# A change to a kernel

A Trainium2 kernel in raw Bass. Each change is traced through the code before it is run; then its result is given, and at the end why.

## The inputs

The reference program's inputs, by name, type and shape:

~~~text
x: float32 [128, 64, 128]
ctx_1024: float32 [128, 64, 128]
mask_BxS2_bf1: bool [128, 64]
L0_xattn_W_q: float32 [128, 128]
L0_xattn_b_q: float32 [128]
L0_xattn_W_k: float32 [128, 128]
L0_xattn_b_k: float32 [128]
L0_xattn_W_v: float32 [128, 128]
L0_xattn_b_v: float32 [128]
L0_xattn_W_o: float32 [128, 128]
L0_xattn_b_o: float32 [128]
L0_ffn_ln_w: float32 [128]
L0_ffn_ln_b: float32 [128]
L0_ffn_router_w: float32 [128, 8]
L0_ffn_gate_w: float32 [8, 128, 256]
L0_ffn_up_w: float32 [8, 128, 256]
L0_ffn_down_w: float32 [8, 256, 128]
L0_ffn_sh_gate: float32 [128, 256]
L0_ffn_sh_up: float32 [128, 256]
L0_ffn_sh_down: float32 [256, 128]
L1_xattn_Wq: float32 [128, 128]
L1_xattn_bq: float32 [128]
L1_xattn_Wkv: float32 [128, 256]
L1_xattn_bkv: float32 [256]
L1_xattn_Wo: float32 [128, 128]
L1_xattn_bo: float32 [128]
L1_ffn_W1: float32 [512, 128]
L1_ffn_b1: float32 [512]
L1_ffn_W2: float32 [128, 512]
L1_ffn_b2: float32 [128]
L2_xattn_Wq: float32 [128, 128]
L2_xattn_bq: float32 [128]
L2_xattn_Wk: float32 [128, 128]
L2_xattn_bk: float32 [128]
L2_xattn_Wv: float32 [128, 128]
L2_xattn_bv: float32 [128]
L2_ffn_rhs: float32 [128, 128]
L3_xattn_Wq: float32 [128, 128]
L3_xattn_bq: float32 [128]
L3_xattn_Wkv: float32 [128, 256]
L3_xattn_bkv: float32 [256]
L3_xattn_Wo: float32 [128, 128]
L3_xattn_bo: float32 [128]
L3_ffn_w_gate: int32 [384, 128]
L3_ffn_w_up: int32 [384, 128]
L3_ffn_w_down: int32 [128, 384]
~~~

## The kernel

This version passes the check below. Parts that the changes do not touch are left out, as marked.

~~~python
import math
from contextlib import ExitStack
import numpy as np
import concourse.bass as bass
from concourse import mybir
# ... lines 6 to 11 stand in the diff
P = 128
TOKENS = 128 * 64
TILES = TOKENS // P
SEQ = 64
LANES = 4
ROUNDS = TILES // LANES
HEADS, HD = 16, 8
EPS = 1e-5
# ... lines 20 to 25 stand in the diff
LOGISTIC, LOGISTIC_STEPS = 3.9, 10
STOP = 8
class Steps:
    def __init__(self, sem, base, names, ahead, rounds):
        self.sem, self.base, self.names, self.ahead, self.rounds = sem, base, names, ahead, rounds
    def at(self, i, name):
        if name in self.ahead:
            if isinstance(i, int) and i == 0:
                return self.base + self.ahead.index(name) + 1
            round_before = len(self.names)
            return i * len(self.names) + (self.base + len(self.ahead) + self.names.index(name) + 1 - round_before)
        left_out = 0
        if isinstance(i, int) and i == self.rounds - 1:
            left_out = sum(n in self.ahead for n in self.names[:self.names.index(name)])
# ... lines 40 to 46 stand in the diff
        sem = lambda name: ctx.enter_context(nc.semaphore(name))
        x = sb("x", [P, TILES, P])
        stats = sb("stats", [P, TILES, 6])
        mean = sb("mean", [P, TILES])
        agg = sb("agg", [P, 4, TILES])
        rstd = sb("rstd", [P, TILES])
        vpe = sb("vpe", [P, TILES])
        minus_half = sb("minus_half", [P, TILES])
        half = sb("half", [P, TILES])
        ident = sb("ident", [P, P])
# ... lines 57 to 61 left out
        def part(width):
            where[0] += width
            return area[:, where[0] - width:where[0]]
# ... lines 65 to 68 left out
        gate_up = part(EXPERTS * 2 * FFN0).rearrange("p (e n) -> p e n", e=EXPERTS)
        down0 = part(2 * EXPERTS * P).rearrange("p (c n) -> p c n", c=2)
        shared_gu = part(2 * FFN0)
        shared_dn = part(2 * P).rearrange("p (c n) -> p c n", c=2)
        router = part(EXPERTS)
        ln_w = part(P)
        ln_b = part(P)
        rank = part(EXPERTS)
        rstd2 = part(TILES)
        key_mask = part(TILES * SEQ // 4).bitcast(U8).rearrange("p (t k) -> p t k", k=SEQ)
        am = [part(SEQ // 2).bitcast(BF16) for _ in range(LANES)]
# ... lines 80 to 90 stand in the diff
        att[3] = attention_weights()
        f_wq = part(P)
# ... lines 93 to 128 left out
        ones = sb("ones", [P, P])
        magic = sb("magic", [P, 1])
        scratch = sb("scratch", [P, 1])
# ... lines 132 to 138 left out
        EARLY = 2
        end = [TOKENS * FFN1 // P]
        def lane(name, shape):
# ... lines 142 to 144 left out
            for l in range(EARLY, LANES):
                end[0] -= width
                flat = area[0:shape[0], end[0]:end[0] + width]
                if len(shape) > 2:
                    names = "abc"[:len(shape) - 1]
                    flat = flat.rearrange(f"p ({' '.join(names)}) -> p {' '.join(names)}", **dict(zip(names, shape[1:])))
                rest.append(flat)
            return first + rest
        xn = lane("xn", [P, P])
# ... lines 154 to 159 left out
        mx = lane("mx", [P, 16])
        prob = lane("prob", [P, 16, SEQ])
        probT = lane("probT", [P, 8, P])
        rc = lane("rc", [P, 8, 2])
        fx = lane("fx", [P, 16])
# ... lines 165 to 170 stand in the diff
        ps_s = [pb(f"ps{l}", [P, 1024]) for l in range(LANES)]
        ps_a = [p_[:, 0:512] for p_ in ps_s]
        ps_b = [p_[:, 512:1024] for p_ in ps_s]
        wide_a = [ps_s[WIDE + l][:, 0:512] for l in range(WIDE)]
        wide_b = [ps_s[WIDE + l][:, 512:1024] for l in range(WIDE)]
        loaded = {n: sem(f"loaded_{n}") for n in ("x", "const", "att0", "att1", "att3", "ffn0", "ffn1", "late")}
        ctx_in = [sem(f"ctx_in{l}") for l in range(LANES)]
        dve_sem = [sem(f"dve_done{l}") for l in range(LANES)]
        act_sem = [sem(f"act_done{l}") for l in range(LANES)]
# ... lines 180 to 185 stand in the diff
        stored = sem("stored")
        x_tiles = dram["x"].rearrange("(t p) d -> p t d", p=P)
        ctx_tiles = dram["ctx_1024"].rearrange("(t p) d -> t p d", p=P)
        out_tiles = out.rearrange("(t p) d -> p t d", p=P)
        layers = {}
        base = [dict(dve=0, act=0, pe=0, pool=0, ctx=0) for _ in range(LANES)]
        def declare(key, rounds, dve=(), act=(), pe=(), pool=(), context=False, lanes=LANES, ahead={}):
            lay = dict(rounds=rounds, lanes=lanes, ctx=base[0]["ctx"])
            for n, names, sems in (("dve", dve, dve_sem), ("act", act, act_sem), ("pe", pe, pe_sem), ("pool", pool, pool_sem)):
                lay[n] = [Steps(sems[l], base[l][n], names, ahead.get(n, []), rounds) for l in range(lanes)]
                for l in range(lanes):
                    base[l][n] += rounds * len(names)
            for l in range(lanes):
                base[l]["ctx"] += 16 * rounds if context else 0
            layers[key] = lay
        def attention_layer(L):
            masked = L == 0
            declare(f"att{L}", ROUNDS, context=True,
                    dve=["mx", "sub"] + ["fx"] * masked + ["xn"] + ["fs"] * masked + ["rc", "o", "fin", "st"] + ["am"] * masked + ["v"],
                    act=["exp", "probT", "oT", "xc", "k", "q"],
                    pe=["s", "probT", "pv", "T", "oT", "y", "qk", "v"],
                    pool=["bo"] + ["zero"] * masked + ["kx"],
# ... lines 208 to 215 stand in the diff
        declare("ffn1b", QROUNDS, lanes=WIDE, dve=["hc", "hb", "yb", "fin", "st"], act=["hr"], pe=["y"])
        declare("freq", ROUNDS, context=True, dve=["xs", "q", "kb", "p", "pm", "ps", "pz", "vb", "r", "rm", "rs", "rz", "fin", "st"],
                act=["xf", "cf", "qk", "g", "gT"], pe=["dft", "pq", "pk", "pv", "qk", "g", "gT", "y"])
# ... lines 219 to 226 stand in the diff
        act_chain = sem("act_chain")
        to_pe = sem("column_ready")
        from_pe = sem("column_turned")
        norm_ready = sem("norm_ready")
        hidden_scaled = sem("hidden_scaled")
# ... lines 232 to 236 left out
        def _(sp):
# ... lines 238 to 244 left out
            def weights(L):
# ... lines 246 to 248 left out
                for n in ("bv", "bo"):
                    sp.dma_start(w[n], dram[f"a{L}_{n}"].to_broadcast([P, P])).then_inc(loaded[f"att{L}"], 16)
                if L == 0:
                    keys = dram["mask_BxS2_bf1"].rearrange("o (t b k) -> o b t k", b=2, k=SEQ)
                    for b in range(2):
# ... lines 254 to 261 stand in the diff
                sp.dma_start(where_, dram[n]).then_inc(loaded["ffn1"], 16)
            sp.dma_start(b2[:], dram["b2"].to_broadcast([P, P])).then_inc(loaded["ffn1"], 16)
            def ctx_loads(key):
# ... lines 265 to 276 left out
                else:
                    for l in range(LANES):
                        load(0, l, "T")
# ... lines 280 to 286 stand in the diff
                for l in range(WIDE):
                    sp.wait_ge(dve_sem[l], layers["ffn1b"]["dve"][l].end())
                for n, where_ in LATE:
                    sp.dma_start(where_, dram[n]).then_inc(loaded["late"], 16)
# ... lines 291 to 294 left out
            last = layers[ORDER[STOP - 1]]
            for l in range(last["lanes"]):
# ... lines 297 to 303 stand in the diff
            fill_count = [0]
            def fill(fills):
                for where_, value in fills:
                    if fill_count[0]:
                        pool.wait_ge(filled, fill_count[0])
                    nc.gpsimd.memset(where_, value).then_inc(filled, 1)
                    fill_count[0] += 1
            def lane_fills(lanes):
# ... lines 312 to 318 stand in the diff
            pool.wait_ge(filled, fill_count[0])
            deviations(0)
            def attention(L):
# ... lines 322 to 330 left out
                def body(i, more):
                    for l in range(LANES):
                        t = i * LANES + l
                        pool.wait_ge(dve_sem[l], lay["dve"][l].at(i, "mx"))
                        nc.gpsimd.tensor_tensor(x[:, t, :], x[:, t, :], w["bo"], ALU.add).then_inc(pool_sem[l], 1)
                    if L == 0:
                        for l in range(LANES):
                            pool.wait_ge(act_sem[l], lay["act"][l].at(i, "exp"))
                            nc.gpsimd.nop(nofuse=True)
                            nc.gpsimd.tensor_scalar(prob[l][:, :, 32:64], prob[l][:, :, 32:64], half_pad[:, 1:2], None, ALU.mult).then_inc(pool_sem[l], 1)
                    if more:
                        spread(i + 1)
# ... lines 343 to 347 left out
            if STOP >= 2:
                deviations(1)
                chain = [0]
                def step(ins):
                    chain[0] += 1
                    ins.then_inc(pool_chain, 1)
                    pool.wait_ge(pool_chain, chain[0])
                pool.wait_ge(rstd_ready, 2)
                step(nc.gpsimd.tensor_tensor(rstd2, rstd[:], rstd[:], ALU.mult))
# ... lines 357 to 362 stand in the diff
            if STOP >= 4:
                deviations(3)
# ... lines 365 to 368 left out
                    pool.wait_ge(dve_sem[l], layers["ffn1b"]["dve"][l].end())
# ... lines 370 to 376 left out
                    pool.wait_ge(dve_sem[l], layers["ffn1b"]["dve"][l].end())
# ... lines 378 to 384 left out
        def _(act):
            def attention(L):
# ... lines 387 to 404 left out
                def body(i, more):
                    pe = [lambda n, l=l: act.wait_ge(pe_sem[l], lay["pe"][l].at(i, n)) for l in range(LANES)]
                    for l in range(LANES):
                        act.wait_ge(dve_sem[l], lay["dve"][l].at(i, "sub"))
                        nc.scalar.activation(prob[l][:], prob[l][:], ACT.Exp).then_inc(act_sem[l], 1)
                    for l in range(LANES):
                        pe[l]("probT")
                        nc.scalar.copy(probT[l][:], ps_s[l][:]).then_inc(act_sem[l], 1)
                    for l in range(LANES):
                        pe[l]("oT")
                        nc.scalar.copy(oT[l][:], ps_a[l][:, 384:512]).then_inc(act_sem[l], 1)
                    if more:
                        inputs(i + 1)
                inputs(0)
                with nc.scalar.Fori(0, ROUNDS - 1) as i:
                    body(i, True)
                body(ROUNDS - 1, False)
# ... lines 422 to 457 stand in the diff
                        for c, bank in enumerate((ps_s[l][:, 0:512], ps_s[l][:, 512:1024], wide_b[l][:], wide_a[l][:])):
                            act.wait_ge(pe_sem[l], lay["pe"][l].at(i, f"m{c}"))
                            nc.scalar.activation(hidden[:, i * WIDE + l, c * 512:c * 512 + 512], bank, ACT.Gelu,
                                                 bias=b1[:, c:c + 1], scale=qs[:, 8:9]).then_inc(act_sem[l], 1)
# ... lines 462 to 467 left out
            if STOP >= 5:
# ... lines 469 to 472 left out
                with nc.scalar.Fori(0, ROUNDS) as i:
# ... lines 474 to 481 left out
                    for l in range(LANES):
                        pe[l]("g")
                        nc.scalar.copy(fl[l]["g"], ps_b[l][:, 0:128]).then_inc(act_sem[l], 1)
                    for l in range(LANES):
# ... lines 486 to 496 stand in the diff
                    for l in range(WIDE):
                        pe[l]("xnT")
                        nc.scalar.copy(ff[l]["xnT"], wide_b[l][:, 0:256]).then_inc(act_sem[l], 1)
# ... lines 500 to 504 left out
                        nc.scalar.activation(ff[l]["silu"][:, 512:768], wide_a[l][:, 0:256], ACT.Silu).then_inc(act_sem[l], 1)
        @block.tensor
        def _(te):
            te.wait_ge(loaded["const"], 16 * 6)
            te.wait_ge(filled, FILLS)
            def attention(L):
# ... lines 511 to 514 left out
                def inputs(i):
                    for l in range(LANES):
                        te.wait_ge(dve_sem[l], lay["dve"][l].at(i, "xn"))
                        nc.tensor.transpose(ps_b[l][:, 0:128], xn[l][:], ident[:])
                        te.wait_ge(ctx_in[l], i * 16 + (lay["ctx"] + 16))
                        nc.tensor.transpose(ps_b[l][:, 128:256], cx[l][:], ident[:]).then_inc(pe_sem[l], 1)
# ... lines 521 to 572 left out
                with nc.tensor.Fori(0, ROUNDS - 1) as i:
                    body(i, True)
# ... lines 575 to 619 stand in the diff
                te.wait_ge(to_pe, n + 1)
                nc.tensor.transpose(ps_a[0][0:columns, 0:128], gcol[:, 0:columns], ident[:]).then_inc(from_pe, 1)
                te.wait_ge(to_pe, n + 2)
                nc.tensor.matmul(ps_b[0][:, 0:columns], ones[0:columns, :], gdiag[0:columns, 0:columns], start=True, stop=True).then_inc(from_pe, 1)
# ... lines 624 to 715 left out
                            mm = nc.tensor.transpose(wide_b[l][:, k * 128:k * 128 + 128], ff[l]["xn"][:, k * 128:k * 128 + 128], ident[:])
# ... lines 717 to 728 left out
                                mm = nc.tensor.matmul(wide_b[l][:, k * 128:k * 128 + 128], ff[l]["hT"][:, c * 256 + k * 128:c * 256 + k * 128 + 128],
                                                      dw[:, c, :], start=(c == 0), stop=(c == 2))
                        mm.then_inc(pe_sem[l], 1)
        @block.vector
        def _(dve):
            count = [0]
            def step(ins):
                count[0] += 1
                ins.then_inc(dve_chain, 1)
                dve.wait_ge(dve_chain, count[0])
            TT, TS, STT = nc.vector.tensor_tensor, nc.vector.tensor_scalar, nc.vector.scalar_tensor_tensor
# ... lines 740 to 748 left out
            def finished(key):
                for l in range(layers[key]["lanes"]):
                    dve.wait_ge(dve_sem[l], layers[key]["dve"][l].end())
# ... lines 752 to 829 left out
            attention(0, 1)
# ... lines 831 to 903 stand in the diff
                dve.wait_ge(from_pe, n + 1)
                step(nc.vector.tensor_reduce(grow[0:columns], ps_a[0][0:columns, 0:128], AX.X, ALU.max))
                TS(gdiag[0:columns, 0:columns], ident[0:columns, 0:columns], grow[0:columns], None, ALU.mult).then_inc(to_pe, 1)
# ... lines 907 to 1151 left out
                        TT(ff[l]["hT"][:, 512:768], ff[l]["silu"][:, 512:768], wide_a[l][:, 256:512], ALU.mult).then_inc(dve_sem[l], 1)
# ... lines 1153 to 1168 left out
    both = filt[:FREQ].copy()
# ... lines 1170 to 1183 left out
    return dict(c_dft=twice(forward), c_idft=twice(inverse), c_unit=np.ascontiguousarray(units.transpose(1, 0, 2)),
                c_wave=np.tile(1.0 + 0.1 * wave, 2).astype(np.float32).reshape(P, 1))
def kernel(**inputs):
# ... lines 1187 to 1218 left out
    r = _np.arange(128)
    d["c_ident"] = _np.eye(128, dtype=_np.float32)
# ... lines 1221 to 1226 stand in the diff
    arrays, dram = {}, {}
    for n, v in d.items():
        v = _np.ascontiguousarray(v)
# ... lines 1230 to 1235 stand in the diff
~~~

## The check

Each version is built for the chip and then run in the instruction-level simulator with its race detector on. The run must end, and the outputs must be finite and agree with the reference within bounds. A version can fail by a data race, a semaphore race, a deadlock, NaN or inf, wrong values, a read of memory that it has not written, or a refusal by the build. The simulator fills memory that was never written with NaN and refuses most reads of bytes that still belong to an earlier tile.

## Change 1, to the kernel above

~~~diff
--- before.py
+++ after.py
@@ -6,6 +6,7 @@
 F32 = mybir.dt.float32
 BF16 = mybir.dt.bfloat16
 U8 = mybir.dt.uint8
+I32 = mybir.dt.int32
 ALU = mybir.AluOpType
 ACT = mybir.ActivationFunctionType
 AX = mybir.AxisListType
@@ -20,6 +21,8 @@
 MASKED = 1e30
 MAGIC = 1.5 * 2 ** 23
 EXPERTS, FFN0, FFN1, FFN3 = 8, 256, 512, 384
+SLOT_ROUNDS = -(-(TILES + EXPERTS - 1) // LANES)
+SLOTS = SLOT_ROUNDS * LANES
 GROUP = 4
 WIDE = 2
 FREQ = SEQ // 2 + 1
@@ -40,7 +43,7 @@
         return i * len(self.names) + (self.base + len(self.ahead) + self.names.index(name) + 1 - left_out)
     def end(self):
         return self.base + self.rounds * len(self.names)
-def build_program(nc, dram, out):
+def build_program(nc, dram, out, rows_in, rows_out):
     with ExitStack() as ctx:
         sb = lambda name, shape, dt=F32: ctx.enter_context(nc.sbuf_tensor(name, shape, dt))
         pb = lambda name, shape: ctx.enter_context(nc.psum_tensor(name, shape, F32))
@@ -80,11 +83,21 @@
         minus_masked = part(P // 2).bitcast(BF16)
         w_raw = part(2 * FFN1).rearrange("p (k n) -> p k n", k=2)
         w_rnd = part(FFN1)
-        moe = []
-        for l in range(LANES):
-            moe.append(dict(nrm=part(P), nT=part(P), mx=part(1), eq=part(EXPERTS), pick=part(1), one=part(EXPERTS),
-                            th=part(1), w=part(EXPERTS), silu=part(2 * FFN0), h=part(2 * FFN0),
-                            hT=part(2 * FFN0), acc=part(P), red=part(P)))
+        xw = part(TILES * P).rearrange("p (t d) -> p t d", d=P)
+        per_expert = lambda: part(TILES * EXPERTS).rearrange("p (t e) -> p t e", e=EXPERTS)
+        logits, one, before, scan = per_expert(), per_expert(), per_expert(), [per_expert(), per_expert()]
+        earlier = part(P)
+        best, pick, score, slot = part(TILES), part(TILES), part(TILES), part(TILES)
+        slot_i = part(TILES).bitcast(I32)
+        first = part(EXPERTS + 1)
+        used = part(EXPERTS)
+        slot_tile = part(SLOTS)
+        owner = part(SLOTS)
+        owner_i = part(SLOTS).bitcast(I32)
+        rstd_one = part(TILES)
+        mean_rstd = part(TILES)
+        column = [part(1).bitcast(I32) for _ in range(LANES)]
+        zeros = part(P)
         reach = [where[0]]
         hidden = area[:].rearrange("p (g n) -> p g n", n=GROUP * FFN1)
         where[0] = 0
@@ -165,6 +178,11 @@
         o = lane("o", [P, 8, 2, 8])
         oT = lane("oT", [P, P])
         assert max(reach) <= end[0]
+        moe, exp = [], []
+        for l in range(LANES):
+            cuts = lambda flat: dict(t=flat[:, 0:128], tT=flat[:, 128:256], silu=flat[:, 256:512], h=flat[:, 512:768], hT=flat[:, 768:1024])
+            moe.append(cuts(prob[l][:].rearrange("p g k -> p (g k)")))
+            exp.append(cuts(probT[l][:].rearrange("p c k -> p (c k)")))
         kx = [probT[l] for l in range(LANES)]
         xqT = [xc[l][:, 1:3, :].rearrange("p b k -> p (b k)").bitcast(BF16) for l in range(WIDE)]
         hq = [prob[l][:].rearrange("p g k -> p (g k)").bitcast(BF16) for l in range(WIDE)]
@@ -180,6 +198,19 @@
         pe_sem = [sem(f"pe_done{l}") for l in range(LANES)]
         pool_sem = [sem(f"pool_done{l}") for l in range(LANES)]
         filled = sem("filled")
+        scattered = [sem(f"scattered{l}") for l in range(LANES)]
+        slots_in = [sem(f"slots_in{l}") for l in range(LANES)]
+        slots_out = [sem(f"slots_out{l}") for l in range(LANES)]
+        gathered = [sem(f"gathered{l}") for l in range(LANES)]
+        tokens_normed = sem("tokens_normed")
+        tokens_weighted = sem("tokens_weighted")
+        tokens_shifted = sem("tokens_shifted")
+        best_ready = sem("best_ready")
+        tanh_ready = sem("tanh_ready")
+        score_ready = sem("score_ready")
+        one_ready = sem("one_ready")
+        counted = sem("counted")
+        slots_ready = sem("slots_ready")
         x_stats = sem("x_stats")
         rstd_ready = sem("rstd_ready")
         vpe_ready = sem("vpe_ready")
@@ -208,8 +239,11 @@
                     ahead=dict(dve=["xn"] + ["am"] * masked + ["v"], act=["xc", "k", "q"], pe=["T", "qk", "v"], pool=["kx"]))
         QROUNDS = TILES // GROUP // WIDE
         attention_layer(0)
-        declare("ffn0", ROUNDS, dve=["xn", "nrm", "nw", "nb", "mx", "eq", "pick", "one", "th", "w", "xw", "sh", "h", "acc", "acc2", "sel", "red", "fin", "st"],
-                act=["nT", "tanh", "ssilu", "xwT", "silu", "hT"], pe=["nT", "lg", "sh", "xwT", "gu", "hT", "sdn", "dn"])
+        declare("ffn0a", ROUNDS, dve=["sh", "acc", "acc2"], act=["lg", "ssilu", "hT", "in", "nT"], pe=["lg", "sh", "hT", "sdn", "nT"],
+                ahead=dict(act=["in", "nT"], pe=["nT"]))
+        declare("ffn0s", ROUNDS, act=["sc"], pool=["col"], ahead=dict(act=["sc"], pool=["col"]))
+        declare("ffn0b", SLOT_ROUNDS, dve=["h"], act=["silu", "hT", "o", "xT"], pe=["gu", "hT", "dn", "T"], ahead=dict(act=["xT"], pe=["T"]))
+        declare("ffn0c", ROUNDS, dve=["fin", "st"], pool=["col"], ahead=dict(pool=["col"]))
         attention_layer(1)
         declare("ffn1a", QROUNDS, lanes=WIDE, dve=["xs", "xn", "xr", "xc", "xT", "hmx", "hmn"], act=["g0", "g1", "g2", "g3"],
                 pe=["xT", "m0", "m1", "m2", "m3"])
@@ -219,8 +253,8 @@
         declare("ffn2", QROUNDS, lanes=WIDE, dve=["xs", "xn", "amax", "ls", "ls2", "inv", "y", "yr", "yc", "yT", "a", "b", "fin", "st"], pe=["yT", "mm"])
         attention_layer(3)
         declare("ffn3", TILES // 2 // WIDE, lanes=WIDE, dve=["xn", "h0", "h1", "fin"], act=["xnT", "s0", "s1"], pe=["xnT", "gu0", "gu1", "y"])
-        ORDER = ["att0", "ffn0", "att1", "ffn1b", "freq", "ffn2", "att3", "ffn3"]
-        FILLS = 4 * LANES + 4
+        ORDER = ["att0", "ffn0c", "att1", "ffn1b", "freq", "ffn2", "att3", "ffn3"]
+        FILLS = 4 * LANES + 5
         LATE_FILLS = FILLS + 4 * (LANES - EARLY)
         dve_chain = sem("dve_chain")
         pool_chain = sem("pool_chain")
@@ -254,8 +288,9 @@
                         sp.dma_start(key_mask[64 * b:64 * b + 64], keys[:, b].to_broadcast([SEQ, TILES, SEQ])).then_inc(loaded["const"], 16)
                     for n, where_ in (("gate_up", gate_up), ("down0", down0), ("shared_gu", shared_gu), ("shared_dn", shared_dn), ("router", router)):
                         sp.dma_start(where_, dram[n]).then_inc(loaded["ffn0"], 16)
-                    for n, where_ in (("ln_w", ln_w), ("ln_b", ln_b), ("c_rank", rank)):
+                    for n, where_ in (("ln_w", ln_w), ("ln_b", ln_b), ("c_rank", rank), ("c_slot_tile", slot_tile)):
                         sp.dma_start(where_, dram[n].to_broadcast([P, where_.shape[1]])).then_inc(loaded["ffn0"], 16)
+                    sp.dma_start(earlier, dram["c_earlier"]).then_inc(loaded["ffn0"], 16)
             weights(0)
             weights(1)
             for n, where_ in (("w12", w_raw), ("b1", b1[:])):
@@ -280,7 +315,32 @@
                     with nc.sync.Fori(0, ROUNDS - 2) as i:
                         for l in range(LANES):
                             load(i + 1, l, "T")
+            sp.wait_ge(filled, FILLS)
+            to_slots = rows_in.rearrange("(l k p) d -> l p k d", l=LANES, p=P)
+            for l in range(LANES):
+                sp.dma_start(to_slots[l], zeros.unsqueeze(1).to_broadcast([P, SLOT_ROUNDS, P])).then_inc(slots_out[l], 16)
             ctx_loads("att0")
+            if STOP >= 2:
+                lay = layers["ffn0b"]
+                in_tiles, out_tiles_ = rows_in.rearrange("(k p) d -> k p d", p=P), rows_out.rearrange("(k p) d -> k p d", p=P)
+                for l in range(LANES):
+                    sp.wait_ge(scattered[l], 16 * ROUNDS)
+                def load_slots(i):
+                    for l in range(LANES):
+                        if not (isinstance(i, int) and i == 0):
+                            sp.wait_ge(pe_sem[l], lay["pe"][l].at(i - 1, "T"))
+                        sp.dma_start(exp[l]["t"], in_tiles[i * LANES + l]).then_inc(slots_in[l], 16)
+                def store_slots(i):
+                    for l in range(LANES):
+                        sp.wait_ge(act_sem[l], lay["act"][l].at(i, "o"))
+                        sp.dma_start(out_tiles_[i * LANES + l], moe[l]["t"]).then_inc(slots_out[l], 16)
+                load_slots(0)
+                load_slots(1)
+                with nc.sync.Fori(0, SLOT_ROUNDS - 2) as i:
+                    store_slots(i)
+                    load_slots(i + 2)
+                store_slots(SLOT_ROUNDS - 2)
+                store_slots(SLOT_ROUNDS - 1)
             if STOP >= 3:
                 ctx_loads("att1")
             if STOP >= 5:
@@ -297,7 +357,7 @@
                 sp.wait_ge(dve_sem[l], last["dve"][l].end())
             sp.dma_start(out_tiles, x[:]).then_inc(stored, 16)
             sp.wait_ge(stored, 16)
-            for n, count in (("att1", 8), ("ffn0", 8), ("ffn1", 3)):
+            for n, count in (("att1", 8), ("ffn0", 10), ("ffn1", 3)):
                 sp.wait_ge(loaded[n], 16 * count)
         @block.gpsimd
         def _(pool):
@@ -312,7 +372,7 @@
                 for l in lanes:
                     fill([(vflat[l][:], 0.0), (qb[l][:], 0.0), (vbd[l][0:64, :, 32:33], 1.0), (vbd[l][64:128, :, 33:34], 1.0)])
             lane_fills(range(LANES))
-            fill([(minus_half[:], -0.5), (ones[:], 1.0), (magic[:], MAGIC), (half[:], 0.5)])
+            fill([(minus_half[:], -0.5), (ones[:], 1.0), (magic[:], MAGIC), (half[:], 0.5), (zeros, 0.0)])
             def deviations(n):
                 pool.wait_ge(vpe_ready, n + 1)
                 nc.gpsimd.tensor_tensor(rstd[:], vpe[:], minus_half[:], ALU.pow).then_inc(rstd_ready, 1)
@@ -357,6 +417,49 @@
                 step(nc.gpsimd.tensor_scalar(rstd2, rstd2, -EPS, 1.0 + EPS, ALU.mult, ALU.add))
                 step(nc.gpsimd.tensor_tensor(rstd2, rstd2, minus_half[:], ALU.pow))
                 nc.gpsimd.tensor_tensor(rstd2, rstd2, rstd[:], ALU.mult).then_inc(rstd_ready, 1)
+                pool.wait_ge(loaded["ffn0"], 16 * 10)
+                with nc.gpsimd.Fori(0, ROUNDS) as i:
+                    four = xw[:, bass.ds(i * LANES, LANES), :]
+                    pool.wait_ge(tokens_normed, i * LANES + LANES)
+                    nc.gpsimd.nop(nofuse=True)
+                    nc.gpsimd.tensor_tensor(four, four, ln_w.unsqueeze(1).to_broadcast([P, LANES, P]), ALU.mult).then_inc(tokens_weighted, 1)
+                    pool.wait_ge(tokens_weighted, i + 1)
+                    nc.gpsimd.nop(nofuse=True)
+                    nc.gpsimd.tensor_tensor(four, four, ln_b.unsqueeze(1).to_broadcast([P, LANES, P]), ALU.add).then_inc(tokens_shifted, 1)
+                pool.wait_ge(slots_ready, 1)
+                for l in range(LANES):
+                    pool.wait_ge(slots_out[l], 16)
+                def column_of(lay, i):
+                    for l in range(LANES):
+                        nc.gpsimd.tensor_copy(column[l], slot_i[:, bass.ds(i * LANES + l, 1)]).then_inc(pool_sem[l], 1)
+                def scatter(i):
+                    lay = layers["ffn0s"]
+                    column_of(lay, i)
+                    for l in range(LANES):
+                        pool.wait_ge(pool_sem[l], lay["pool"][l].at(i, "col"))
+                        pool.wait_ge(act_sem[l], lay["act"][l].at(i, "sc"))
+                        nc.gpsimd.nop(nofuse=True)
+                        nc.gpsimd.indirect_dma_start(rows_in, bass.IndirectOffsetOnAxis(ap=column[l], axis=0), moe[l]["t"], None).then_inc(scattered[l], 16)
+                scatter(0)
+                with nc.gpsimd.Fori(0, ROUNDS - 1) as i:
+                    for l in range(LANES):
+                        pool.wait_ge(scattered[l], i * 16 + 16)
+                    scatter(i + 1)
+                for l in range(LANES):
+                    pool.wait_ge(scattered[l], 16 * ROUNDS)
+                    pool.wait_ge(slots_out[l], 16 * (SLOT_ROUNDS + 1))
+                def gather(i):
+                    lay = layers["ffn0c"]
+                    column_of(lay, i)
+                    for l in range(LANES):
+                        pool.wait_ge(pool_sem[l], lay["pool"][l].at(i, "col"))
+                        nc.gpsimd.nop(nofuse=True)
+                        nc.gpsimd.indirect_dma_start(exp[l]["t"], None, rows_out, bass.IndirectOffsetOnAxis(ap=column[l], axis=0)).then_inc(gathered[l], 16)
+                gather(0)
+                with nc.gpsimd.Fori(0, ROUNDS - 1) as i:
+                    for l in range(LANES):
+                        pool.wait_ge(dve_sem[l], layers["ffn0c"]["dve"][l].at(i, "fin"))
+                    gather(i + 1)
             if STOP >= 3:
                 deviations(2)
                 attention(1)
@@ -422,36 +525,76 @@
             act.wait_ge(filled, FILLS)
             attention(0)
             if STOP >= 2:
-                lay = layers["ffn0"]
+                lay = layers["ffn0a"]
                 act.wait_ge(act_chain, 1)
                 nc.scalar.activation(scratch[:], magic[:], ACT.Silu, scale=0.0).then_inc(act_chain, 1)
-                with nc.scalar.Fori(0, ROUNDS) as i:
+                def inputs(i):
+                    act.wait_ge(tokens_shifted, i + 1)
+                    for l in range(LANES):
+                        nc.scalar.copy(moe[l]["t"], xw[:, i * LANES + l, :]).then_inc(act_sem[l], 1)
+                    for l in range(LANES):
+                        act.wait_ge(pe_sem[l], lay["pe"][l].at(i, "nT"))
+                        nc.scalar.copy(moe[l]["tT"], ps_a[l][:, 0:128]).then_inc(act_sem[l], 1)
+                def body(i, more):
                     pe = [lambda n, l=l: act.wait_ge(pe_sem[l], lay["pe"][l].at(i, n)) for l in range(LANES)]
-                    dve = [lambda n, l=l: act.wait_ge(dve_sem[l], lay["dve"][l].at(i, n)) for l in range(LANES)]
-                    for l in range(LANES):
-                        pe[l]("nT")
-                        nc.scalar.copy(moe[l]["nT"], ps_a[l][:, 0:128]).then_inc(act_sem[l], 1)
-                    for l in range(LANES):
-                        dve[l]("mx")
-                        nc.scalar.activation(moe[l]["th"], moe[l]["mx"], ACT.Tanh, scale=0.5).then_inc(act_sem[l], 1)
+                    for l in range(LANES):
+                        pe[l]("lg")
+                        nc.scalar.copy(logits[:, i * LANES + l, :], ps_a[l][:, 128:128 + EXPERTS]).then_inc(act_sem[l], 1)
                         pe[l]("sh")
-                        nc.scalar.activation(moe[l]["silu"][:, 0:FFN0], ps_b[l][:, 0:FFN0], ACT.Silu).then_inc(act_sem[l], 1)
-                    for l in range(LANES):
-                        pe[l]("xwT")
-                        nc.scalar.copy(probT[l][:], ps_s[l][:]).then_inc(act_sem[l], 1)
+                        nc.scalar.activation(moe[l]["silu"], ps_b[l][:, 0:FFN0], ACT.Silu).then_inc(act_sem[l], 1)
+                    for l in range(LANES):
+                        pe[l]("hT")
+                        nc.scalar.copy(moe[l]["hT"], ps_a[l][:, 256:512]).then_inc(act_sem[l], 1)
+                    if more:
+                        inputs(i + 1)
+                inputs(0)
+                with nc.scalar.Fori(0, ROUNDS - 1) as i:
+                    body(i, True)
+                body(ROUNDS - 1, False)
+                act.wait_ge(best_ready, 1)
+                nc.scalar.activation(score, best, ACT.Tanh, scale=0.5).then_inc(tanh_ready, 1)
+                act.wait_ge(score_ready, 1)
+                def scored(i, l):
+                    t = i * LANES + l
+                    nc.scalar.activation(moe[l]["t"], xw[:, t, :], ACT.Identity, scale=score[:, bass.ds(t, 1)]).then_inc(act_sem[l], 1)
+                for l in range(LANES):
+                    scored(0, l)
+                with nc.scalar.Fori(0, ROUNDS - 1) as i:
+                    for l in range(LANES):
+                        act.wait_ge(scattered[l], i * 16 + 16)
+                        scored(i + 1, l)
+                act.wait_ge(act_chain, 2)
+                nc.scalar.activation(scratch[:], magic[:], ACT.Silu, scale=0.0).then_inc(act_chain, 1)
+                lay = layers["ffn0b"]
+                def inputs(i):
+                    for l in range(LANES):
+                        act.wait_ge(pe_sem[l], lay["pe"][l].at(i, "T"))
+                        nc.scalar.copy(exp[l]["tT"], ps_a[l][:, 0:128]).then_inc(act_sem[l], 1)
+                def body(i, more):
+                    pe = [lambda n, l=l: act.wait_ge(pe_sem[l], lay["pe"][l].at(i, n)) for l in range(LANES)]
                     for l in range(LANES):
                         pe[l]("gu")
-                        nc.scalar.activation(moe[l]["silu"][:, FFN0:2 * FFN0], ps_a[l][:, 0:FFN0], ACT.Silu).then_inc(act_sem[l], 1)
+                        nc.scalar.activation(exp[l]["silu"], ps_b[l][:, 0:FFN0], ACT.Silu).then_inc(act_sem[l], 1)
                     for l in range(LANES):
                         pe[l]("hT")
-                        nc.scalar.copy(moe[l]["hT"], ps_b[l][:]).then_inc(act_sem[l], 1)
+                        nc.scalar.copy(exp[l]["hT"], ps_a[l][:, 128:384]).then_inc(act_sem[l], 1)
+                    for l in range(LANES):
+                        pe[l]("dn")
+                        act.wait_ge(slots_out[l], i * 16 + 16)
+                        nc.scalar.copy(moe[l]["t"], ps_a[l][:, 384:512]).then_inc(act_sem[l], 1)
+                    if more:
+                        inputs(i + 1)
+                inputs(0)
+                with nc.scalar.Fori(0, SLOT_ROUNDS - 1) as i:
+                    body(i, True)
+                body(SLOT_ROUNDS - 1, False)
             if STOP >= 3:
-                act.wait_ge(act_chain, 2)
+                act.wait_ge(act_chain, 3)
                 attention(1)
             if STOP >= 4:
                 act.wait_ge(loaded["ffn1"], 16 * 3)
                 lay = layers["ffn1a"]
-                act.wait_ge(act_chain, 3)
+                act.wait_ge(act_chain, 4)
                 nc.scalar.activation(scratch[:], magic[:], ACT.Gelu, scale=0.0).then_inc(act_chain, 1)
                 with nc.scalar.Fori(0, QROUNDS) as i:
                     for l in range(WIDE):
@@ -486,11 +629,11 @@
                         pe[l]("gT")
                         nc.scalar.copy(fl[l]["gT"], ps_a[l][:, 0:128]).then_inc(act_sem[l], 1)
             if STOP >= 7:
-                act.wait_ge(act_chain, 4)
+                act.wait_ge(act_chain, 5)
                 attention(3)
             if STOP >= 8:
                 lay = layers["ffn3"]
-                act.wait_ge(act_chain, 5)
+                act.wait_ge(act_chain, 6)
                 nc.scalar.activation(scratch[:], magic[:], ACT.Silu, scale=0.0).then_inc(act_chain, 1)
                 with nc.scalar.Fori(0, TILES // 2 // WIDE) as i:
                     pe = [lambda n, l=l: act.wait_ge(pe_sem[l], lay["pe"][l].at(i, n)) for l in range(WIDE)]
@@ -575,45 +718,69 @@
                 body(ROUNDS - 1, False)
             attention(0)
             if STOP >= 2:
-                lay = layers["ffn0"]
-                te.wait_ge(loaded["ffn0"], 16 * 8)
-                with nc.tensor.Fori(0, ROUNDS) as i:
+                lay = layers["ffn0a"]
+                te.wait_ge(loaded["ffn0"], 16 * 10)
+                def inputs(i, before):
+                    for l in range(LANES):
+                        te.wait_ge(act_sem[l], lay["act"][l].at(i, "in"))
+                        if before is not None:
+                            te.wait_ge(dve_sem[l], lay["dve"][l].at(before, "acc2"))
+                        nc.tensor.transpose(ps_a[l][:, 0:128], moe[l]["t"], ident[:]).then_inc(pe_sem[l], 1)
+                def body(i, more):
                     dve = [lambda n, l=l: te.wait_ge(dve_sem[l], lay["dve"][l].at(i, n)) for l in range(LANES)]
                     act = [lambda n, l=l: te.wait_ge(act_sem[l], lay["act"][l].at(i, n)) for l in range(LANES)]
                     for l in range(LANES):
-                        dve[l]("nb")
-                        nc.tensor.transpose(ps_a[l][:, 0:128], moe[l]["nrm"], ident[:]).then_inc(pe_sem[l], 1)
-                    for l in range(LANES):
                         act[l]("nT")
-                        nc.tensor.matmul(ps_a[l][:, 128:128 + EXPERTS], moe[l]["nT"], router, start=True, stop=True).then_inc(pe_sem[l], 1)
-                        nc.tensor.matmul(ps_b[l][:], moe[l]["nT"], shared_gu, start=True, stop=True).then_inc(pe_sem[l], 1)
+                        nc.tensor.matmul(ps_a[l][:, 128:128 + EXPERTS], moe[l]["tT"], router, start=True, stop=True).then_inc(pe_sem[l], 1)
+                        nc.tensor.matmul(ps_b[l][:], moe[l]["tT"], shared_gu, start=True, stop=True).then_inc(pe_sem[l], 1)
                     for l in range(LANES):
                         dve[l]("sh")
-                        for e in range(EXPERTS):
-                            mm = nc.tensor.transpose(ps_s[l][:, e * 128:e * 128 + 128], prob[l][:, 2 * e:2 * e + 2, :], ident[:])
-                        mm.then_inc(pe_sem[l], 1)
-                    for l in range(LANES):
-                        act[l]("xwT")
-                        for e in range(EXPERTS):
-                            mm = nc.tensor.matmul(ps_a[l][:], probT[l][:, e, :], gate_up[:, e, :], start=(e == 0), stop=(e == EXPERTS - 1))
-                        mm.then_inc(pe_sem[l], 1)
-                    for l in range(LANES):
-                        dve[l]("h")
-                        for c in range(4):
-                            mm = nc.tensor.transpose(ps_b[l][:, c * 128:c * 128 + 128], moe[l]["h"][:, c * 128:c * 128 + 128], ident[:])
+                        for c in range(2):
+                            mm = nc.tensor.transpose(ps_a[l][:, 256 + c * 128:384 + c * 128], moe[l]["h"][:, c * 128:c * 128 + 128], ident[:])
                         mm.then_inc(pe_sem[l], 1)
                     for l in range(LANES):
                         act[l]("hT")
                         for c in range(2):
-                            mm = nc.tensor.matmul(ps_a[l][:, 0:128], moe[l]["hT"][:, c * 128:c * 128 + 128], shared_dn[:, c, :], start=(c == 0), stop=(c == 1))
-                        mm.then_inc(pe_sem[l], 1)
-                    for l in range(LANES):
-                        dve[l]("acc2")
-                        for half_ in range(2):
-                            for c in range(2):
-                                mm = nc.tensor.matmul(ps_s[l][:, half_ * 512:half_ * 512 + 512], moe[l]["hT"][:, 256 + c * 128:256 + c * 128 + 128],
-                                                      down0[:, c, half_ * 512:half_ * 512 + 512], start=(c == 0), stop=(c == 1))
-                        mm.then_inc(pe_sem[l], 1)
+                            mm = nc.tensor.matmul(ps_b[l][:, 0:128], moe[l]["hT"][:, c * 128:c * 128 + 128], shared_dn[:, c, :], start=(c == 0), stop=(c == 1))
+                        mm.then_inc(pe_sem[l], 1)
+                    if more:
+                        inputs(i + 1, i)
+                inputs(0, None)
+                with nc.tensor.Fori(0, ROUNDS - 1) as i:
+                    body(i, True)
+                body(ROUNDS - 1, False)
+                te.wait_ge(one_ready, 1)
+                nc.tensor.matmul(ps_a[0][:], earlier, one.rearrange("p t e -> p (t e)"), start=True, stop=True)
+                nc.tensor.matmul(ps_b[0][:], ones[:], one.rearrange("p t e -> p (t e)"), start=True, stop=True).then_inc(counted, 1)
+                te.wait_ge(slots_ready, 1)
+                lay = layers["ffn0b"]
+                def inputs(i, before):
+                    for l in range(LANES):
+                        te.wait_ge(slots_in[l], i * 16 + 16)
+                        if before is not None:
+                            te.wait_ge(act_sem[l], lay["act"][l].at(before, "o"))
+                        nc.tensor.transpose(ps_a[l][:, 0:128], exp[l]["t"], ident[:]).then_inc(pe_sem[l], 1)
+                def body(i, more):
+                    mine = [te.value_load(owner_i[0:1, bass.ds(i * LANES + l, 1)], min_val=0, max_val=EXPERTS - 1) for l in range(LANES)]
+                    for l in range(LANES):
+                        te.wait_ge(act_sem[l], lay["act"][l].at(i, "xT"))
+                        nc.tensor.matmul(ps_b[l][:], exp[l]["tT"], gate_up[:, mine[l], :], start=True, stop=True).then_inc(pe_sem[l], 1)
+                    for l in range(LANES):
+                        te.wait_ge(dve_sem[l], lay["dve"][l].at(i, "h"))
+                        for c in range(2):
+                            mm = nc.tensor.transpose(ps_a[l][:, 128 + c * 128:256 + c * 128], exp[l]["h"][:, c * 128:c * 128 + 128], ident[:])
+                        mm.then_inc(pe_sem[l], 1)
+                    for l in range(LANES):
+                        te.wait_ge(act_sem[l], lay["act"][l].at(i, "hT"))
+                        for c in range(2):
+                            mm = nc.tensor.matmul(ps_a[l][:, 384:512], exp[l]["hT"][:, c * 128:c * 128 + 128], down0[:, c, bass.ds(mine[l] * P, P)], start=(c == 0), stop=(c == 1))
+                        mm.then_inc(pe_sem[l], 1)
+                    if more:
+                        inputs(i + 1, i)
+                inputs(0, None)
+                with nc.tensor.Fori(0, SLOT_ROUNDS - 1) as i:
+                    body(i, True)
+                body(SLOT_ROUNDS - 1, False)
             if STOP >= 3:
                 attention(1)
             def turn(columns, n):
@@ -831,73 +998,81 @@
             if STOP >= 2:
                 finished("att0")
                 moments()
-                dve.wait_ge(loaded["ffn0"], 16 * 8)
+                dve.wait_ge(loaded["ffn0"], 16 * 10)
                 dve.wait_ge(rstd_ready, 3)
-                lay = layers["ffn0"]
+                with nc.vector.Fori(0, TILES) as t:
+                    TS(xw[:, t, :], x[:, t, :], mean[:, bass.ds(t, 1)], rstd2[:, bass.ds(t, 1)], ALU.subtract, ALU.mult).then_inc(tokens_normed, 1)
+                dve.wait_ge(tokens_normed, TILES)
+                step(TS(rstd_one, rstd[:], 1.0, None, ALU.add))
+                step(TT(mean_rstd, mean[:], rstd[:], ALU.mult))
+                lay = layers["ffn0a"]
                 with nc.vector.Fori(0, ROUNDS) as i:
-                    pe = [lambda n, l=l: dve.wait_ge(pe_sem[l], lay["pe"][l].at(i, n)) for l in range(LANES)]
-                    act = [lambda n, l=l: dve.wait_ge(act_sem[l], lay["act"][l].at(i, n)) for l in range(LANES)]
                     own = [lambda n, l=l: dve.wait_ge(dve_sem[l], lay["dve"][l].at(i, n)) for l in range(LANES)]
                     for l in range(LANES):
-                        t, m = i * LANES + l, moe[l]
-                        TS(xn[l][:], x[:, t, :], mean[:, bass.ds(t, 1)], rstd[:, bass.ds(t, 1)], ALU.subtract, ALU.mult).then_inc(dve_sem[l], 1)
-                        TS(m["nrm"], x[:, t, :], mean[:, bass.ds(t, 1)], rstd2[:, bass.ds(t, 1)], ALU.subtract, ALU.mult).then_inc(dve_sem[l], 1)
-                    for l in range(LANES):
-                        m = moe[l]
-                        own[l]("nrm")
-                        TT(m["nrm"], m["nrm"], ln_w, ALU.mult).then_inc(dve_sem[l], 1)
-                        own[l]("nw")
-                        TT(m["nrm"], m["nrm"], ln_b, ALU.add).then_inc(dve_sem[l], 1)
-                    for l in range(LANES):
-                        m = moe[l]
-                        pe[l]("lg")
-                        lg = ps_a[l][:, 128:128 + EXPERTS]
-                        nc.vector.tensor_reduce(m["mx"], lg, AX.X, ALU.max).then_inc(dve_sem[l], 1)
-                        own[l]("mx")
-                        STT(m["eq"], lg, m["mx"], rank, ALU.is_equal, ALU.mult).then_inc(dve_sem[l], 1)
-                        own[l]("eq")
-                        nc.vector.tensor_reduce(m["pick"], m["eq"], AX.X, ALU.max).then_inc(dve_sem[l], 1)
-                        own[l]("pick")
-                        TS(m["one"], m["eq"], m["pick"], None, ALU.is_equal).then_inc(dve_sem[l], 1)
-                        act[l]("tanh")
-                        TS(m["th"], m["th"], 0.5, 0.5, ALU.mult, ALU.add).then_inc(dve_sem[l], 1)
-                        own[l]("th")
-                        TS(m["w"], m["one"], m["th"], None, ALU.mult).then_inc(dve_sem[l], 1)
-                        own[l]("w")
-                        TT(prob[l][:].rearrange("p (e j) k -> p e (j k)", j=2), m["nrm"].unsqueeze(1).to_broadcast([P, EXPERTS, P]),
-                           m["w"].unsqueeze(2).to_broadcast([P, EXPERTS, P]), ALU.mult).then_inc(dve_sem[l], 1)
-                    for l in range(LANES):
-                        m = moe[l]
-                        act[l]("ssilu")
-                        TT(m["h"][:, 0:FFN0], m["silu"][:, 0:FFN0], ps_b[l][:, FFN0:2 * FFN0], ALU.mult).then_inc(dve_sem[l], 1)
-                    for l in range(LANES):
-                        m = moe[l]
-                        act[l]("silu")
-                        TT(m["h"][:, FFN0:2 * FFN0], m["silu"][:, FFN0:2 * FFN0], ps_a[l][:, FFN0:2 * FFN0], ALU.mult).then_inc(dve_sem[l], 1)
+                        dve.wait_ge(act_sem[l], lay["act"][l].at(i, "ssilu"))
+                        TT(moe[l]["h"], moe[l]["silu"], ps_b[l][:, FFN0:2 * FFN0], ALU.mult).then_inc(dve_sem[l], 1)
+                    for l in range(LANES):
                         t = i * LANES + l
-                        TT(m["acc"], x[:, t, :], xn[l][:], ALU.add).then_inc(dve_sem[l], 1)
-                    for l in range(LANES):
-                        t, m = i * LANES + l, moe[l]
-                        m = moe[l]
-                        pe[l]("sdn")
+                        TS(x[:, t, :], x[:, t, :], rstd_one[:, bass.ds(t, 1)], mean_rstd[:, bass.ds(t, 1)], ALU.mult, ALU.subtract).then_inc(dve_sem[l], 1)
+                    for l in range(LANES):
+                        t = i * LANES + l
+                        dve.wait_ge(pe_sem[l], lay["pe"][l].at(i, "sdn"))
                         own[l]("acc")
-                        TT(m["acc"], m["acc"], ps_a[l][:, 0:128], ALU.add).then_inc(dve_sem[l], 1)
-                    for l in range(LANES):
-                        t, m = i * LANES + l, moe[l]
-                        pe[l]("dn")
-                        TT(prob[l][:].rearrange("p (e j) k -> p e (j k)", j=2), ps_s[l][:].rearrange("p (e d) -> p e d", e=EXPERTS),
-                           m["one"].unsqueeze(2).to_broadcast([P, EXPERTS, P]), ALU.mult).then_inc(dve_sem[l], 1)
-                        own[l]("sel")
-                        nc.vector.tensor_reduce(m["red"], prob[l][:].rearrange("p (e j) k -> p (j k) e", j=2), AX.X, ALU.add).then_inc(dve_sem[l], 1)
-                        own[l]("red")
-                        TT(x[:, t, :], m["acc"], m["red"], ALU.add).then_inc(dve_sem[l], 1)
+                        TT(x[:, t, :], x[:, t, :], ps_b[l][:, 0:128], ALU.add).then_inc(dve_sem[l], 1)
+                finished("ffn0a")
+                for l in range(LANES):
+                    dve.wait_ge(act_sem[l], layers["ffn0a"]["act"][l].end())
+                every = [P, TILES, EXPERTS]
+                step(nc.vector.tensor_reduce(best, logits, AX.X, ALU.max))
+                TT(scan[0], logits, best.unsqueeze(2).to_broadcast(every), ALU.is_equal).then_inc(best_ready, 1)
+                dve.wait_ge(best_ready, 1)
+                step(TT(scan[1], scan[0], rank.unsqueeze(1).to_broadcast(every), ALU.mult))
+                step(nc.vector.tensor_reduce(pick, scan[1], AX.X, ALU.max))
+                TT(one, scan[1], pick.unsqueeze(2).to_broadcast(every), ALU.is_equal).then_inc(one_ready, 1)
+                dve.wait_ge(tanh_ready, 1)
+                TS(score, score, 0.5, 0.5, ALU.mult, ALU.add).then_inc(score_ready, 1)
+                dve.wait_ge(counted, 1)
+                flat = lambda v: v.rearrange("p t e -> p (t e)")
+                step(nc.vector.tensor_copy(flat(scan[0]), ps_b[0][:]))
+                step(TT(flat(before), ps_a[0][:], flat(scan[0]), ALU.subtract))
+                src, dst, reach_ = scan[0], scan[1], 1
+                while reach_ < TILES:
+                    TT(dst[:, reach_:], src[:, reach_:], src[:, 0:TILES - reach_], ALU.add)
+                    step(nc.vector.tensor_copy(dst[:, 0:reach_], src[:, 0:reach_]))
+                    src, dst, reach_ = dst, src, 2 * reach_
+                step(TT(before, before, src, ALU.add))
+                step(TS(used, src[:, TILES - 1, :], P / 2 - 0.5, 1.0 / P, ALU.add, ALU.mult))
+                step(TS(used, used, MAGIC, None, ALU.add))
+                step(TS(used, used, MAGIC, None, ALU.subtract))
+                step(nc.vector.memset(first[:, 0:1], 0.0))
+                for e in range(EXPERTS):
+                    step(TT(first[:, e + 1:e + 2], first[:, e:e + 1], used[:, e:e + 1], ALU.add))
+                step(STT(before, first[:, 0:EXPERTS].unsqueeze(1).to_broadcast(every), float(P), before, ALU.mult, ALU.add))
+                step(TT(before, before, one, ALU.mult))
+                step(nc.vector.tensor_reduce(slot, before, AX.X, ALU.add))
+                step(TS(slot_i, slot, 0.0, None, ALU.add))
+                step(nc.vector.memset(owner, 0.0))
+                for e in range(1, EXPERTS):
+                    step(STT(owner, slot_tile, first[:, e:e + 1], owner, ALU.is_ge, ALU.add))
+                TS(owner_i, owner, 0.0, None, ALU.add).then_inc(slots_ready, 1)
+                lay = layers["ffn0b"]
+                with nc.vector.Fori(0, SLOT_ROUNDS) as i:
+                    for l in range(LANES):
+                        dve.wait_ge(act_sem[l], lay["act"][l].at(i, "silu"))
+                        TT(exp[l]["h"], exp[l]["silu"], ps_b[l][:, FFN0:2 * FFN0], ALU.mult).then_inc(dve_sem[l], 1)
+                lay = layers["ffn0c"]
+                with nc.vector.Fori(0, ROUNDS) as i:
                     for l in range(LANES):
                         t = i * LANES + l
-                        own[l]("fin")
+                        dve.wait_ge(gathered[l], i * 16 + 16)
+                        TT(x[:, t, :], x[:, t, :], exp[l]["t"], ALU.add).then_inc(dve_sem[l], 1)
+                    for l in range(LANES):
+                        t = i * LANES + l
+                        dve.wait_ge(dve_sem[l], lay["dve"][l].at(i, "fin"))
                         nc.vector.nop(nofuse=True)
                         nc.vector.bn_stats(stats[:, t, :], x[:, t, :]).then_inc(dve_sem[l], 1)
             if STOP >= 3:
-                finished("ffn0")
+                finished("ffn0c")
                 moments()
                 attention(1, 4)
             def everywhere(columns, n):
@@ -1221,6 +1396,8 @@
     d["c_head_mask"] = ((r[:, None] % 64 // 8 == _np.arange(8)) * _np.float32(8 ** -0.5)).astype(_np.float32)
     d["c_causal"] = -(r[:, None] % 64 < _np.arange(64)).astype(_np.float32)
     d["c_rank"] = (EXPERTS - _np.arange(EXPERTS, dtype=_np.float32)).reshape(1, -1)
+    d["c_slot_tile"] = _np.arange(SLOTS, dtype=_np.float32).reshape(1, -1)
+    d["c_earlier"] = (r[:, None] < r[None]).astype(_np.float32)
     d.update(spectral_constants())
     d["c_half_pad"] = _np.stack([_np.where(r % 64 < 32, 32.0, 0.0), _np.where(r % 64 < 32, 0.0, 1.0)], axis=1).astype(_np.float32)
     nc = _bacc.Bacc("TRN2", target_bir_lowering=False, num_devices=1)
@@ -1230,6 +1407,8 @@
         arrays[f"in_{n}"] = v
         dram[n] = nc.dram_tensor(f"in_{n}", v.shape, _mybir.dt.from_np(v.dtype), kind="ExternalInput").ap()
     out = nc.dram_tensor("out", (8192, 128), F32, kind="ExternalOutput").ap()
-    build_program(nc, dram, out)
+    rows_in = nc.dram_tensor("rows_in", (SLOTS * P, P), F32, kind="Internal").ap()
+    rows_out = nc.dram_tensor("rows_out", (SLOTS * P, P), F32, kind="Internal").ap()
+    build_program(nc, dram, out, rows_in, rows_out)
     res = _run(nc, [arrays], core_ids=[0])
     return res.results[0]["out"].reshape(128, 64, 128)
~~~

### Trace

1. The hunks, in the diff's order.
   - Constants: `I32`; `SLOT_ROUNDS = -(-71 // 4) = 18`; `SLOTS = 72`. `build_program` gains `rows_in` and `rows_out`.
   - `area`: the old `moe` parts go. `xw`, `logits`, `one`, `before`, `scan`, `slot_i`, `owner_i`, `column`, `zeros` and others come.
   - `moe[l]` now cuts `prob[l]`, and `exp[l]` cuts `probT[l]`, 1024 columns each.
   - 25 semaphores are added: four groups of four, and nine single.
   - `ffn0` becomes `ffn0a`, `ffn0s`, `ffn0b`, `ffn0c`; `FILLS` is 21.
   - SP: two more loads, zero fill of `rows_in`, slot loads and stores, final count 10.
   - Pool: fifth fill, weighting of `xw`, scatter, gather.
   - Act: new bodies, `act_chain` numbers up by one. PE: new bodies, counting matmuls, `value_load`. DVE: normalisation, routing, accumulation.
   - Host: `c_slot_tile`, `c_earlier`, two internal DRAM tensors.

2. Constants and space. Loads on `ffn0`: 5 + 4 + 1 = 10, matching every `16 * 10`. Fills: 4*4 + 5 = 21. Old `moe` took 4*2075 = 8300 floats. The new parts take 8192 + 2560 + 128 + 256 + 64 + 9 + 8 + 216 + 128 + 4 + 128 = 11693, so growth is 3393 floats. `assert max(reach) <= end[0]` guards it, but the attention weights and several lane widths are left out, so the total cannot be formed. This stays a residual risk.

3. Do the `Steps` numbers match issue order? For `ffn0a` act, the ahead pair gives in=1, nT=2; body 0 gives lg=3, ssilu=4, hT=5, then in(1)=6. The formula gives 5 + 2 + 3 + 1 - 5 = 6. Round 15 ends at 80 = `end()`. For `ffn0b` pe: T(0)=1, gu=2, hT=3, dn=4, T(1)=5; formula 4 + 1 + 3 + 1 - 4 = 5. Last dn = 17*4 + 4 = 72. `ffn0s` and `ffn0c` col give i + 1. All agree.

4. Token preparation. DVE writes `xw[:, t, :]` 64 times; Pool waits `i * LANES + LANES`, so 4, 8, ..., 64. The second Pool operation waits `tokens_weighted` i + 1. Act waits `tokens_shifted` i + 1 before its copies. DVE waits `tokens_normed` at `TILES`, then steps `rstd_one` and `mean_rstd`. The in-place x*(1+rstd) - mean*rstd equals the old x + xn, and nothing else reads x then.

5. PSUM in `ffn0a`, lane 0, round 0. PE transposes into `ps_a` 0:128 and Act copies it. PE writes lg in `ps_a` and sh in `ps_b`. Act reads lg, then sh; DVE waits `ssilu` before reading `ps_b`. Could PE's transposes into `ps_a` 256:512 collide with Act's lg read? PE waits dve `sh`, which follows `ssilu`, which follows the lg copy on the same strict FIFO engine. Act reads hT; only then does PE write `ps_b` 0:128, then DVE reads it. T of round 1 waits `acc2` of round 0. Round 15 ends alike, without inputs.

6. Reuse in SBUF there. `t` is overwritten after Act saw nT; `tT` after it saw `sh`; `silu` after pe `hT`, behind DVE's read; `h` after sdn; `hT` after the next lg, behind sdn on PE. Each write has its wait. At entry, `prob` and `probT` belong to att0, but `tokens_shifted` follows `finished("att0")`.

7. Counting. `one` is 64*8 = 512 columns, exactly a bank. PE waits `one_ready`, after DVE's final `ps_b[0]` read and Act's final `ps_a[0]` read. `earlier[k,m] = k<m` gives the exclusive count in a tile. `before = ps_a - totals`, plus the inclusive scan, gives the global exclusive count. Each DVE operation has one PSUM input.

8. The scan runs reach 1, 2, 4, 8, 16, 32: six swaps, so `src` ends as `scan[0]`. Inside, `TT(dst[:, reach_:], ...)` has no increment; only the following copy is stepped. Can the next pass read the TT's output early? The TT precedes the copy on VectorE's strict FIFO; the Trainium skill's VectorE page says the semaphore or one intervening DVE operation removes the stale read, and both are present. No stale value follows.

9. Values. used = round((n + 63.5)/128): n = 128k gives k + 0.496, so k; n = 128k + 1 gives k + 0.504, so k + 1. The sum is at most 64 + 7 = 71, below 72. `owner` counts `slot_tile >= first[e]` for e = 1..7, so it stays in 0..7; empty experts are skipped correctly. Rank times equality leaves one winner, so `slot` is unique per token. The int32 writes hold exact values below 9216. The score is sigmoid of the best logit, as before.

10. Scatter. The zero fill covers 4 groups of 18*128 rows, and Pool waits all four `slots_out` at 16. `column[l]` is rewritten only after `scattered` i*16 + 16. `moe[l]["t"]` is rewritten by `scored(i + 1, l)` after the same value. Could four lanes in flight write one row? The slots are distinct by step 9, so the skill's unique-index rule is kept. Whether the detector treats an indirect write as the whole tensor is not shown.

11. Slot loop. SP waits every `scattered` at 256. load(0) brings `slots_in` to 16; load(1) waits T(0), which consumed 16, so no two loads share a count. Loop trip 0 stores 0 and loads 2 after T(1); trip 15 stores 15 and loads 17; then 16 and 17 are stored. Act's o(0) needs 16 from the fill, o(1) needs 32 from store 0, o(17) needs 288. Pool waits 16*19 = 304, reached by the final store. Is there a cycle? T(1) needs load 1 and o(0); load 1 needs only T(0). There is none.

12. PSUM in `ffn0b`. T in `ps_a` is read before gu. DVE reads `ps_b` before PE's hT transposes. Act reads hT before dn is written at 384:512; o is read before the next T. The next gu follows DVE's h. Lane 0's first T waits `slots_ready`, after DVE's reads of both banks. `exp` reuse: `tT` after gu, `silu` after hT, `h` via the next silu, `hT` after dn.

13. Registers. `value_load` reads `owner_i` at row 0 after `slots_ready`. The slices `gate_up[:, mine[l], :]` (512 columns) and `down0[:, c, mine*128 : +128]` match the old expert layout.

14. Gather. Pool's 304 wait follows o(17), behind the last T, so `exp[l]["t"]` is free. gather(i + 1) waits `fin` of i in all lanes, which covers `column` too. All 72 tiles of `rows_out` are stored. Att1 writes `prob` only after `gathered`, behind the last stores.

15. `act_chain`: ffn0 takes 1 to 2, experts 2 to 3, att1 waits 3, Gelu 4, att3 5, ffn3 6. The increment inside attention is left out, but the uniform shift matches one added increment.

16. Weighing. No fault was found in order, counts, values or coverage. The riskiest new access is the write of `moe[l]["t"]` by o while stores and scatters read it; `act.wait_ge(slots_out[l], i * 16 + 16)` closes it, with `scattered` at 256 ahead of the slot loads. What remains is unseen space and the detector's view of concurrent scatters. The forecast is a pass.

Verdict before the run: it passes the check (chance of passing: 75 in 100).

### Result

The version passed the check.

## Why change 1 passed

A near version failed with a data race:

~~~text
PsumBankConflict: PSUM bank conflict (core 0): PE WRITE(ps0) and the earlier DVE READ(ps0) both use PSUM bank 1, partitions 0-31, and nothing orders them: the earlier instruction is DVE instruction #986 and engine PE is only synchronized with DVE instructions through #981.
Prior Instruction I-2604 : DVE TensorTensor wait:S[dve_done0]>=R[DVE_tmp_2601] out=[dt.float32@x_set:R[DVE_tmp_2518][[8192, 128], [1, 128]]] in=[dt.float32@x_set:R[DVE_tmp_2518][[8192, 128], [1, 128]], dt.float32@ps0_set+512:[[1024, 128], [1, 128]]] op=AluOpType.add  update:S[dve_done0]++1
[cut]
~~~

From that version to this one (the hunks that bear on the fault; 2 others are left out):

~~~diff
--- before.py
+++ after.py
@@ -240,6 +240,6 @@
         QROUNDS = TILES // GROUP // WIDE
         attention_layer(0)
-        declare("ffn0a", ROUNDS, dve=["sh", "acc", "acc2"], act=["nT", "lg", "ssilu", "hT", "in"], pe=["nT", "lg", "sh", "hT", "sdn"],
-                ahead=dict(act=["in"]))
+        declare("ffn0a", ROUNDS, dve=["sh", "acc", "acc2"], act=["lg", "ssilu", "hT", "in", "nT"], pe=["lg", "sh", "hT", "sdn", "nT"],
+                ahead=dict(act=["in", "nT"], pe=["nT"]))
         declare("ffn0s", ROUNDS, act=["sc"], pool=["col"], ahead=dict(act=["sc"], pool=["col"]))
         declare("ffn0b", SLOT_ROUNDS, dve=["h"], act=["silu", "hT", "o", "xT"], pe=["gu", "hT", "dn", "T"], ahead=dict(act=["xT"], pe=["T"]))
@@ -721,10 +721,13 @@
                 lay = layers["ffn0a"]
                 te.wait_ge(loaded["ffn0"], 16 * 10)
-                with nc.tensor.Fori(0, ROUNDS) as i:
+                def inputs(i, before):
+                    for l in range(LANES):
+                        te.wait_ge(act_sem[l], lay["act"][l].at(i, "in"))
+                        if before is not None:
+                            te.wait_ge(dve_sem[l], lay["dve"][l].at(before, "acc2"))
+                        nc.tensor.transpose(ps_a[l][:, 0:128], moe[l]["t"], ident[:]).then_inc(pe_sem[l], 1)
+                def body(i, more):
                     dve = [lambda n, l=l: te.wait_ge(dve_sem[l], lay["dve"][l].at(i, n)) for l in range(LANES)]
                     act = [lambda n, l=l: te.wait_ge(act_sem[l], lay["act"][l].at(i, n)) for l in range(LANES)]
-                    for l in range(LANES):
-                        act[l]("in")
-                        nc.tensor.transpose(ps_a[l][:, 0:128], moe[l]["t"], ident[:]).then_inc(pe_sem[l], 1)
                     for l in range(LANES):
                         act[l]("nT")
@@ -741,4 +744,10 @@
                             mm = nc.tensor.matmul(ps_b[l][:, 0:128], moe[l]["hT"][:, c * 128:c * 128 + 128], shared_dn[:, c, :], start=(c == 0), stop=(c == 1))
                         mm.then_inc(pe_sem[l], 1)
+                    if more:
+                        inputs(i + 1, i)
+                inputs(0, None)
+                with nc.tensor.Fori(0, ROUNDS - 1) as i:
+                    body(i, True)
+                body(ROUNDS - 1, False)
                 te.wait_ge(one_ready, 1)
                 nc.tensor.matmul(ps_a[0][:], earlier, one.rearrange("p t e -> p (t e)"), start=True, stop=True)
~~~

The place most likely to break was the round boundary in `ffn0a`. DVE reads `ps_b[l][:, 0:128]` for `acc2` of round i. PE's shared matmul of round i + 1 then writes all of `ps_b[l]`.

PE's `inputs` now has `te.wait_ge(dve_sem[l], lay["dve"][l].at(before, "acc2"))` ahead of the transpose. The body calls `inputs(i + 1, i)`, so that matmul follows the read. The new `declare` puts `nT` ahead, which gives the moved transpose its counts.

The near version had only `act[l]("in")` before that transpose, and Act's `in` waits just `tokens_shifted`. No wait tied PE to `acc2`. Its message names the earlier side: a DVE add with `ps0_set+512` as input and `update:S[dve_done0]++1`, in bank 1. It names the later side only as a PE write. That is likely the shared matmul of the next round. Counting back from #986 over four `acc` operations, #981 is likely lane 3's `sh`, the last DVE result PE had waited for.

The deciding rule comes from the message: both instructions use the bank on the same partitions and nothing orders them. The Trainium skill's PSUM page likewise calls for guarding by bank and quadrant. The simulator pass does not settle the chip; not run.

The trace in hindsight. The forecast was right. Step 5 decided it: "T of round 1 waits `acc2` of round 0" is the wait that the near version lacks, although the step did not name the next shared matmul into `ps_b` as the write it holds back. Step 16 ranked the write of `moe[l]["t"]` as riskiest; the near run points to the `ps_b` reuse instead. Steps 2, 14 and 15 rested partly on left-out lines: the space total, the start of att1, and the increment inside attention. The result settles the space doubt of step 2 and, for this checker, the doubt of step 10 about scatters from four lanes in flight.

To carry over. When a round's first PSUM write moves to an engine chain that starts from data prepared earlier, check that this chain waits for the previous round's last reader of each bank, not only for its new input.
